# A change to a kernel

A Trainium2 kernel in raw Bass. Each change is traced through the code before it is run; then its result is given, and at the end why.

## The inputs

From the reference program:

~~~python
kernel_name = 'mk_dlrm_tower_d1_rec_r8_5de726'
~~~

The reference program's inputs, by name, type and shape:

~~~text
dense_ctx: float32 [1024, 16]
ids: int32 [1024, 32]
tbl_0: float32 [125000, 64]
tbl_1: float32 [125000, 64]
tbl_2: float32 [12500, 64]
tbl_3: float32 [1250, 64]
tbl_4: float32 [1000, 64]
tbl_5: float32 [1000, 64]
tbl_6: float32 [12500, 64]
tbl_7: float32 [1000, 64]
tbl_8: float32 [1250, 64]
tbl_9: float32 [1250, 64]
tbl_10: float32 [125000, 64]
tbl_11: float32 [12500, 64]
tbl_12: float32 [1250, 64]
tbl_13: float32 [1000, 64]
tbl_14: float32 [12500, 64]
tbl_15: float32 [1250, 64]
tbl_16: float32 [1250, 64]
tbl_17: float32 [1250, 64]
tbl_18: float32 [1000, 64]
tbl_19: float32 [1250, 64]
tbl_20: float32 [1250, 64]
tbl_21: float32 [1250, 64]
tbl_22: float32 [1250, 64]
tbl_23: float32 [1000, 64]
tbl_24: float32 [1000, 64]
tbl_25: float32 [1000, 64]
tbl_26: float32 [1250, 64]
tbl_27: float32 [12500, 64]
tbl_28: float32 [12500, 64]
tbl_29: float32 [1250, 64]
tbl_30: float32 [12500, 64]
tbl_31: float32 [1250, 64]
W_top1: float32 [512, 512]
b_top1: float32 [512]
W_top2: float32 [512, 256]
b_top2: float32 [256]
W_top3: float32 [256, 1]
L0_rec_kernel: float32 [64, 496, 64]
~~~

## The kernel

This version passes the check below. Lines that stand in the diff are not repeated here, as marked.

~~~python
from contextlib import ExitStack
import numpy as np
import concourse.bass as bass
from concourse import mybir
F32 = mybir.dt.float32
F32R = mybir.dt.float32r
I32 = mybir.dt.int32
ALU = mybir.AluOpType
ACT = mybir.ActivationFunctionType
P = 128
BATCH, FIELDS, EMBED, DENSE = 1024, 32, 64, 16
HIDDEN1, HIDDEN2 = 512, 256
HALVES = 2
HB = BATCH // HALVES
# ... lines 15 to 88 stand in the diff
        def sb(name, shape, dt=F32):
            return ctx.enter_context(nc.sbuf_tensor(name, shape, dt))
        def pb(name, shape):
            return ctx.enter_context(nc.psum_tensor(name, shape, F32))
        def sem(name):
# ... lines 94 to 100 stand in the diff
        w2_sb = sb("w2_sb", [P, MT1, HIDDEN2])
        w3_sb = sb("w3_sb", [P, MT2])
        gathered = sb("gathered", [P, G_RING, SUBS, P])
# ... lines 104 to 123 stand in the diff
        couple_gathered = [sem(f"couple_gathered{i}") for i in range(G_RING)]
        k_loaded = [sem(f"k_loaded{i}") for i in range(K_RING)]
# ... lines 126 to 131 stand in the diff
        k_lo_by_dve = sem("k_lo_by_dve")
        k_lo_by_pool = sem("k_lo_by_pool")
        block_done = sem("block_done")
# ... lines 135 to 149 stand in the diff
            sp.dma_start(ids_sb[:, :, :], ids.rearrange("(p t) f -> p t f", p=P)).then_inc(ids_loaded, 16)
            def load_weights(n):
                if n >= K_RING:
                    last = sum(LOADS[n - K_RING]) - 1
                    sp.wait_ge(k_hi_ready, last + 1)
                    sp.wait_ge(k_lo_by_dve, lo_count(last, False))
                    if lo_count(last, True):
# ... lines 157 to 163 stand in the diff
            def move_lo(n):
                sp.wait_ge(emb_lo, n + 1)
                sp.dma_start(split[EMBED:P, n % E_RING, 0, :].bitcast(F32), couple_lo[0:EMBED, n % 2, :].bitcast(F32))\
# ... lines 167 to 183 stand in the diff
            sp.dma_start(w2_sb[:, :, :], w2.rearrange("(g p) n -> p g n", p=P)).then_inc(head_loaded, 16)
            sp.dma_start(w3_sb[:, :], w3).then_inc(head_loaded, 16)
            sp.dma_start(b1_sb[:, :], b1).then_inc(head_loaded, 16)
            sp.dma_start(b2_sb[:, :], b2).then_inc(head_loaded, 16)
            for x in range(NPASS):
# ... lines 189 to 211 stand in the diff
                    for t in range(SUBS):
                        f = 2 * m + s
                        pool.indirect_dma_start(
                            gathered[:, n % G_RING, t, s * EMBED:(s + 1) * EMBED], None, tables[f],
                            bass.IndirectOffsetOnAxis(ap=ids_sb[:, h * SUBS + t, f:f + 1], axis=0),
                        ).then_inc(couple_gathered[n % G_RING], 16)
            def split_lo(s):
                load, at = LOAD_OF[s]
                pool.wait_ge(k_hi_ready, s + 1)
                pool.tensor_tensor(k_lo[:, s % S_RING, :], k_raw[:, load % K_RING, at, :],
                                   k_hi[:, s % S_RING, :].bitcast(F32), ALU.subtract).then_inc(k_lo_by_pool, 1)
            pool.wait_ge(ids_loaded, 16)
# ... lines 224 to 230 stand in the diff
        def _(act):
            def split_hi(s):
# ... lines 233 to 283 stand in the diff
                load, at = LOAD_OF[s]
                dve.wait_ge(k_hi_ready, s + 1)
# ... lines 286 to 329 stand in the diff
                for n in COUPLES_AT[x]:
                    if n >= DIRECT:
# ... lines 332 to 343 stand in the diff
                    pe.wait_ge(emb_lo, n + 1)
                else:
# ... lines 346 to 434 stand in the diff
        "dense_rows": dense,
        "k_blocks": k_blocks.reshape(EMBED, -1),
        "w1": get["W_top1"][order.ravel()],
        "b1": get["b_top1"].reshape(MT1, P).T,
        "w2": get["W_top2"],
# ... lines 440 to 446 stand in the diff
    nc = bacc.Bacc("TRN2", target_bir_lowering=False, num_devices=1)
    aps = {name[3:]: nc.dram_tensor(name, a.shape, mybir.dt.from_np(a.dtype), kind="ExternalInput").ap()
           for name, a in arrays.items()}
    y = nc.dram_tensor("out_y", (BATCH, 1), F32, kind="ExternalOutput").ap()
    tables = [aps.pop(f"tbl_{f}") for f in range(FIELDS)]
    interaction_tower(nc, tables=tables, y=y, **aps)
    r = run_bass_kernel_spmd(nc, [arrays], core_ids=[0])
    return r.results[0]["out_y"]
~~~

## The check

Each version is built for the chip and then run in the instruction-level simulator with its race detector on. The run must end, and the outputs must be finite and agree with the reference within bounds. A version can fail by a data race, a semaphore race, a deadlock, NaN or inf, wrong values, a read of memory that it has not written, or a refusal by the build. The simulator fills memory that was never written with NaN and refuses most reads of bytes that still belong to an earlier tile. The race detector takes semaphore waits and drains, with what follows from them, as order. Queue order serves between TensorE's matmuls and transposes, except in the row-tile case below; on another engine it does not order a compute instruction's write after an earlier compute instruction's read, whatever the distance. It also counts as data races, when nothing orders them, two engines on one PSUM bank and 32-partition quadrant, reads included; two matmuls from different row tiles of one tiling mode into one bank and quadrant; and two Pool instructions in which different Q7 cores both read or both write the same 16 partitions, the cores being counted from each operand's start partition. A wait on an engine's compute instruction covers its earlier compute instructions. Most reads of SBUF or PSUM bytes last written under another tensor's name are refused, padding included.

## Change 1, to the kernel above

~~~diff
--- before.py
+++ after.py
@@ -15,74 +15,85 @@
 SUBS = HB // P
 TILES = BATCH // P
 COUPLES = FIELDS // 2
-BLOCKS = [(j, m) for j in range(1, FIELDS) for m in range((j + 1) // 2)]
+MIXED = 2
+def block_list():
+    blocks = []
+    for m in range(COUPLES):
+        even, odd = 2 * m, 2 * m + 1
+        whole = m - m % 2
+        for j in (even, odd):
+            blocks += [(j, 2 * c, 2 * c + 1, c, m) for c in range(whole)]
+            if m % 2 and j == even:
+                blocks.append((j, 2 * m - 2, 2 * m - 1, m - 1, m))
+        if m % 2:
+            blocks.append((odd, even, odd - 2, COUPLES, m))
+            blocks.append((even - 2, odd, odd - 2, COUPLES + 1, m))
+    return blocks
+BLOCKS = block_list()
 NBLK = len(BLOCKS)
 QUAD = 4
 QUADS = NBLK // QUAD
+NPASS = HALVES * QUADS
 GROUP_QUADS = P // (2 * QUAD)
-GROUPS = QUADS // GROUP_QUADS
+GROUPS = -(-QUADS // GROUP_QUADS)
+SEL_WIDTH = 2 * GROUP_QUADS - 2 + 32
 MT1, MT2 = HIDDEN1 // P, HIDDEN2 // P
-K_RING, S_RING, E_RING, G_RING, Y_RING, B_RING = 3, 6, 4, 8, 4, 5
-LOAD_AHEAD, HI_AHEAD, LO_AHEAD = 8, 3, 2
+K_RING, S_RING, E_RING, G_RING, Y_RING, B_RING = 3, 6, 4, 7, 4, 3
+LOAD_AHEAD, HI_AHEAD, LO_AHEAD = 7, 3, 2
 CHUNK_QUADS = 4
-SHARED_COUPLES = 10
-SHARED_FROM = SHARED_COUPLES ** 2 // QUAD
-PASSES = [(h, q) for h in range(HALVES) for q in range(SHARED_FROM)]
-ALONE = len(PASSES)
-PASSES += [(h, q) for q in range(SHARED_FROM, QUADS) for h in range(HALVES)]
-NPASS = len(PASSES)
-def split_of(x):
-    return x if x < ALONE else ALONE + (x - ALONE) // HALVES
-SPLITS = [q for x, (h, q) in enumerate(PASSES) if x < ALONE or h == 0]
-FIRST_PASS = [next(x for x in range(NPASS) if split_of(x) == s) for s in range(len(SPLITS))]
-LAST_PASS = [max(x for x in range(NPASS) if split_of(x) == s) for s in range(len(SPLITS))]
-LOADS = [(first, min(CHUNK_QUADS, end - first))
-         for start, end in ((0, SHARED_FROM), (SHARED_FROM, ALONE), (ALONE, len(SPLITS)))
-         for first in range(start, end, CHUNK_QUADS)]
-LOAD_OF = [(n, s - first) for n, (first, count) in enumerate(LOADS) for s in range(first, first + count)]
-ORDER = [(h, m) for h in range(HALVES) for m in range(SHARED_COUPLES)]
-ORDER += [(h, m) for m in range(SHARED_COUPLES, COUPLES) for h in range(HALVES)]
-NCOUPLE = len(ORDER)
-def used_by(n):
-    h, m = ORDER[n]
-    blocks = [QUAD * x + c for x, (ph, q) in enumerate(PASSES) if ph == h
-              for c in range(QUAD) if BLOCKS[QUAD * q + c][0] // 2 == m]
-    return blocks[0] // QUAD, blocks[-1] // QUAD, blocks[-1] + 1
-USED_BY = [used_by(n) for n in range(NCOUPLE)]
+LOADS = [(h * QUADS + first, min(CHUNK_QUADS, QUADS - first)) for h in range(HALVES)
+         for first in range(0, QUADS, CHUNK_QUADS)]
+LOAD_OF = [(n, x - first) for n, (first, count) in enumerate(LOADS) for x in range(first, first + count)]
+NEEDED = [next((b for b, block in enumerate(BLOCKS) if block[4] == m), 0) for m in range(COUPLES)]
+NEEDED_TO = [max(b for b, block in enumerate(BLOCKS) if block[0] // 2 == m) + 1 for m in range(COUPLES)]
+NCOUPLE = HALVES * COUPLES
 DIRECT = 6
-COUPLE_AHEAD, COUPLE_AHEAD_B = 3, 4
+COUPLE_AHEAD, AHEAD_B = 3, {0: 9, 1: 6, 2: 5, 3: 3, 4: 4, 5: 4, 6: 4, 7: 4}
 def couple_pass(n):
-    ahead = 0 if n < DIRECT else COUPLE_AHEAD_B if n < 2 * SHARED_COUPLES else COUPLE_AHEAD
-    at = USED_BY[n][0] - ahead
-    return max(at, couple_pass(n - 1) if n else 0, USED_BY[n - E_RING][1] if n >= E_RING else 0)
+    h, m = divmod(n, COUPLES)
+    ahead = 0 if n < DIRECT else AHEAD_B.get(m, COUPLE_AHEAD) if h else COUPLE_AHEAD
+    at = [h * QUADS + NEEDED[m] // QUAD - ahead, couple_pass(n - 1) if n else 0]
+    if n >= E_RING:
+        ph, pm = divmod(n - E_RING, COUPLES)
+        at.append((ph * NBLK + NEEDED_TO[pm] - 1) // QUAD)
+    return max(at)
 COUPLES_AT = [[n for n in range(NCOUPLE) if couple_pass(n) == x] for x in range(NPASS)]
+MIXES = [(h, m) for h in range(HALVES) for m in range(1, COUPLES, 2)]
+MIX_AHEAD = 2
+def mixed_done(h, m):
+    return h * NBLK + NEEDED[m - 1] if m > 1 else 0
+def mix_pass(h, m):
+    first = next(b for b, block in enumerate(BLOCKS) if block[3] >= COUPLES and block[4] == m)
+    at = [h * QUADS + first // QUAD - MIX_AHEAD, couple_pass(h * COUPLES + m)]
+    if mixed_done(h, m):
+        at.append((mixed_done(h, m) - 1) // QUAD + 1)
+    return max(at)
 def moved_count(n):
     return sum(k >= DIRECT for k in range(n % E_RING, n + 1, E_RING))
-G0, G1, G2 = 20, 2.5, 60
-L1, L2, L3 = 30, 3, 90
+A1, A2, A3, A4, AE = 16, 70, 84, 96, 3
+GATHER_FROM, GATHER_EVERY, LATE = 20, 3.75, 2.5
+def lo_by_pool(x):
+    return x >= A4 or (A1 <= x < A2 or A3 <= x) and x % AE == 0
+def lo_count(x, pool):
+    return sum(lo_by_pool(k) == pool for k in range(x + 1))
 def gather_pass(n):
-    pace = int(G0 + G1 * (n - 2 * SHARED_COUPLES + 6)) if n >= 2 * SHARED_COUPLES - 6 else 0
+    pace = int(GATHER_FROM + GATHER_EVERY * (n - 11)) if n >= 11 else 0
+    if pace > A2:
+        pace = int(A2 + (pace - A2) * LATE / GATHER_EVERY)
     return max(pace, couple_pass(n - G_RING) + 1 if n >= G_RING else 0)
 GATHERS_AT = [[n for n in range(NCOUPLE) if gather_pass(n) == x] for x in range(NPASS)]
-def lo_by_pool(s):
-    x = FIRST_PASS[s]
-    return x >= L3 or x >= L1 and s % L2 == 0
-def lo_count(s, pool):
-    return sum(lo_by_pool(k) == pool for k in range(s + 1))
-def splits_at(x, ahead):
-    return [s for s, first in enumerate(FIRST_PASS) if max(first - ahead, 0) == x]
-FILLED = [(x, h, q // GROUP_QUADS) for x, (h, q) in enumerate(PASSES) if q % GROUP_QUADS == GROUP_QUADS - 1]
-FILLED_INDEX = {(h, g): i for i, (_, h, g) in enumerate(FILLED)}
+def prepared_at(x, ahead):
+    return range(0 if x == 0 else x + ahead, min(x + ahead + 1, NPASS))
+FILLED = [(h * QUADS + min(GROUP_QUADS * (g + 1), QUADS) - 1, h, g) for h in range(HALVES) for g in range(GROUPS)]
 def pair_index(i, j):
     return i * (2 * FIELDS - i - 1) // 2 + j - i - 1
 def z_row(b, s):
     g, r = divmod(b, GROUP_QUADS * QUAD)
     return g, 32 * (r % QUAD) + 2 * (r // QUAD) + s
-LONE = [b for b, (j, m) in enumerate(BLOCKS) if 2 * m + 1 == j]
-PIECES = [("l1", h, n) for h in range(HALVES) for n in range(MT1)]
-PIECES += [("l2", h, n) for h in range(HALVES) for n in range(MT2)]
-PIECES += [("l3", h, 0) for h in range(HALVES)]
-PIECE = {piece: i for i, piece in enumerate(PIECES)}
+FREE_ROWS = [(GROUPS - 1, 32 * c + 2 * (QUADS % GROUP_QUADS), 32 - 2 * (QUADS % GROUP_QUADS)) for c in range(QUAD)]
+PIECES = [("l1", n) for n in range(MT1)] + [("l2", n) for n in range(MT2)] + [("l3", 0)]
+HEAD_QUADS = [2, 3, 4, 5, 7, 8, 10]
+HEAD_AT = {QUADS + at: i for i, at in enumerate(HEAD_QUADS)}
 def interaction_tower(nc, ids, tables, dense_rows, k_blocks, w1, b1, w2, b2, w3, ident, selector, y):
     ctx = ExitStack()
     with ctx:
@@ -94,7 +105,7 @@
             return ctx.enter_context(nc.semaphore(name))
         ids_sb = sb("ids_sb", [P, TILES, FIELDS], I32)
         ident_sb = sb("ident_sb", [P, P])
-        sel_sb = sb("sel_sb", [P, GROUP_QUADS, 32])
+        sel_sb = sb("sel_sb", [P, SEL_WIDTH])
         b1_sb = sb("b1_sb", [P, MT1])
         b2_sb = sb("b2_sb", [P, MT2])
         w1_sb = sb("w1_sb", [P, GROUPS, HIDDEN1])
@@ -104,20 +115,19 @@
         k_raw = sb("k_raw", [P, K_RING, CHUNK_QUADS, QUAD * P])
         k_hi = sb("k_hi", [P, S_RING, QUAD * P], F32R)
         k_lo = sb("k_lo", [P, S_RING, QUAD * P], F32R)
-        emb = sb("emb", [P, HALVES, COUPLES, HB])
+        emb = sb("emb", [P, HALVES, COUPLES + MIXED, HB])
         split = sb("split", [P, E_RING, 2, HB], F32R)
         couple_hi = sb("couple_hi", [P, 2, HB], F32R)
         couple_lo = sb("couple_lo", [P, 2, HB], F32R)
         prod = sb("prod", [P, Y_RING, 2, HB])
-        z_sb = sb("z_sb", [P, HALVES, GROUPS, HB])
-        y_sb = sb("y_sb", [P, HALVES, SUBS])
-        h1_sb = prod[:, :, :, :].rearrange("p (h a) b n -> p h (a b) n", h=HALVES)
-        h2_sb = k_raw[:, 0, :, :].rearrange("p (h t) n -> p h t n", h=HALVES)
-        bil = pb("bil", [P, B_RING, HB])
-        z_ps = [pb(f"z_ps{h}", [P, HB]) for h in range(HALVES)]
-        couple_ps = pb("couple_ps", [P, HB])
-        l1_banks = [bil[:, i, :] for i in range(B_RING)] + [couple_ps[:, :], z_ps[0][:, :], z_ps[1][:, :]]
-        head_banks = l1_banks + l1_banks[:len(PIECES) - len(l1_banks)]
+        z_sb = sb("z_sb", [P, GROUPS, HB])
+        h1_sb = sb("h1_sb", [P, MT1, HB])
+        h2_sb = sb("h2_sb", [P, MT2, HB])
+        y_sb = sb("y_sb", [P, TILES])
+        bil = [pb(f"bil{i}", [P, 2, HB]) for i in range(B_RING)]
+        z_ps = pb("z_ps", [P, HB])
+        side_ps = pb("side_ps", [P, HB])
+        bil_banks = [bil[i // 2][:, i % 2, :] for i in range(2 * B_RING)]
         ids_loaded = sem("ids_loaded")
         consts_loaded = sem("consts_loaded")
         head_loaded = sem("head_loaded")
@@ -126,6 +136,7 @@
         couple_transposed = sem("couple_transposed")
         emb_kept = sem("emb_kept")
         emb_hi = sem("emb_hi")
+        mixed_kept = sem("mixed_kept")
         emb_lo = sem("emb_lo")
         emb_moved = [sem(f"emb_moved{i}") for i in range(E_RING)]
         k_hi_ready = sem("k_hi_ready")
@@ -135,15 +146,10 @@
         duo_multiplied = sem("duo_multiplied")
         pass_reduced = sem("pass_reduced")
         z_copied = sem("z_copied")
-        dense_placed = [sem(f"dense_placed{i}") for i in range(len(FILLED))]
+        dense_placed = sem("dense_placed")
         head_done = sem("head_done")
         head_kept = sem("head_kept")
         y_stored = sem("y_stored")
-        def wait_lo(engine, s):
-            if lo_by_pool(s):
-                engine.wait_ge(k_lo_by_pool, lo_count(s, True))
-            else:
-                engine.wait_ge(k_lo_by_dve, lo_count(s, False))
         block = ctx.enter_context(nc.Block())
         @block.sync
         def _(sp):
@@ -157,7 +163,7 @@
                         sp.wait_ge(k_lo_by_pool, lo_count(last, True))
                 first, count = LOADS[n]
                 width = QUAD * P
-                src = k_blocks[:, SPLITS[first] * width:(SPLITS[first] + count) * width]
+                src = k_blocks[:, first % QUADS * width:(first % QUADS + count) * width]
                 for d in range(2):
                     dst = k_raw[d * EMBED:(d + 1) * EMBED, n % K_RING, 0:count, :].rearrange("p q n -> p (q n)")
                     sp.dma_start(dst, src).then_inc(k_loaded[n % K_RING], 16)
@@ -167,17 +173,16 @@
                   .then_inc(emb_moved[n % E_RING], 16)
                 sp.dma_start(split[0:EMBED, n % E_RING, 1, :].bitcast(F32), couple_lo[EMBED:P, n % 2, :].bitcast(F32))\
                   .then_inc(emb_moved[n % E_RING], 16)
-            def place_dense(i):
-                _, h, g = FILLED[i]
-                sp.wait_ge(z_copied, i + 1)
-                for f, b in enumerate(LONE):
-                    zg, row = z_row(b, 1)
-                    if zg == g:
-                        sp.dma_start(z_sb[row:row + 1, h, g, :], dense_rows[f:f + 1, h * HB:(h + 1) * HB])\
-                          .then_inc(dense_placed[i], 16)
+            def place_dense(h):
+                sp.wait_ge(z_copied, (h + 1) * GROUPS)
+                f = 0
+                for g, row, rows in FREE_ROWS:
+                    sp.dma_start(z_sb[row:row + rows, g, :], dense_rows[f:f + rows, h * HB:(h + 1) * HB])\
+                      .then_inc(dense_placed, 16)
+                    f += rows
             load_weights(0)
             sp.dma_start(ident_sb[:, :], ident).then_inc(consts_loaded, 16)
-            sp.dma_start(sel_sb[:, :, :], selector.rearrange("p (k c) -> p k c", c=32)).then_inc(consts_loaded, 16)
+            sp.dma_start(sel_sb[:, :], selector).then_inc(consts_loaded, 16)
             load_weights(1)
             load_weights(2)
             sp.dma_start(w1_sb[:, :, :], w1.rearrange("(g p) n -> p g n", p=P)).then_inc(head_loaded, 16)
@@ -189,23 +194,19 @@
                 for n in COUPLES_AT[x]:
                     if n >= DIRECT:
                         move_lo(n)
-                for i, (last, _, _) in enumerate(FILLED):
-                    if last + 2 == x:
-                        place_dense(i)
+                if x == QUADS + 1:
+                    place_dense(0)
                 for n, (first, _) in enumerate(LOADS):
-                    if n >= K_RING and FIRST_PASS[first] - LOAD_AHEAD == x:
+                    if n >= K_RING and first - LOAD_AHEAD == x:
                         load_weights(n)
-            for i, (last, _, _) in enumerate(FILLED):
-                if last + 2 >= NPASS:
-                    place_dense(i)
-            sp.wait_ge(head_kept, len(PIECES))
-            sp.dma_start(y.rearrange("(p t) o -> p (t o)", p=P), y_sb[:, :, :].rearrange("p h t -> p (h t)"))\
-              .then_inc(y_stored, 16)
+            place_dense(HALVES - 1)
+            sp.wait_ge(head_kept, HALVES * len(PIECES))
+            sp.dma_start(y.rearrange("(p t) o -> p (t o)", p=P), y_sb[:, :]).then_inc(y_stored, 16)
             sp.wait_ge(y_stored, 16)
         @block.gpsimd
         def _(pool):
             def gather_couple(n):
-                h, m = ORDER[n]
+                h, m = divmod(n, COUPLES)
                 if n >= G_RING:
                     pool.wait_ge(couple_transposed, n - G_RING + 1)
                 for s in range(2):
@@ -224,7 +225,7 @@
             for x in range(NPASS):
                 for n in GATHERS_AT[x]:
                     gather_couple(n)
-                for s in splits_at(x, LO_AHEAD):
+                for s in prepared_at(x, LO_AHEAD):
                     if lo_by_pool(s):
                         split_lo(s)
         @block.scalar
@@ -233,51 +234,70 @@
                 load, at = LOAD_OF[s]
                 act.wait_ge(k_loaded[load % K_RING], 32 * (load // K_RING + 1))
                 if s >= S_RING:
-                    act.wait_ge(block_done, QUAD * (LAST_PASS[s - S_RING] + 1))
+                    act.wait_ge(block_done, QUAD * (s - S_RING + 1))
                 act.activation(k_hi[:, s % S_RING, :], k_raw[:, load % K_RING, at, :], ACT.Copy)\
                    .then_inc(k_hi_ready, 1)
             def keep_couple(n):
-                h, m = ORDER[n]
+                h, m = divmod(n, COUPLES)
                 act.wait_ge(couple_transposed, n + 1)
                 if n >= E_RING:
-                    act.wait_ge(block_done, USED_BY[n - E_RING][2])
+                    ph, pm = divmod(n - E_RING, COUPLES)
+                    act.wait_ge(block_done, ph * NBLK + NEEDED_TO[pm])
                 if n < DIRECT:
-                    act.activation(emb[:, h, m, :], couple_ps[:, :], ACT.Copy).then_inc(emb_kept, 1)
+                    act.activation(emb[:, h, m, :], side_ps[:, :], ACT.Copy).then_inc(emb_kept, 1)
                 else:
-                    act.activation(emb[:, h, m, :], couple_ps[:, :], ACT.Copy)
+                    act.activation(emb[:, h, m, :], side_ps[:, :], ACT.Copy)
                     act.wait_ge(emb_lo, n - 1)
-                    act.activation(couple_hi[:, n % 2, :], couple_ps[:, :], ACT.Copy).then_inc(emb_kept, 1)
-                act.activation(split[0:EMBED, n % E_RING, 0, :], couple_ps[0:EMBED, :], ACT.Copy)
-                act.activation(split[EMBED:P, n % E_RING, 1, :], couple_ps[EMBED:P, :], ACT.Copy).then_inc(emb_hi, 1)
+                    act.activation(couple_hi[:, n % 2, :], side_ps[:, :], ACT.Copy).then_inc(emb_kept, 1)
+                act.activation(split[0:EMBED, n % E_RING, 0, :], side_ps[0:EMBED, :], ACT.Copy)
+                act.activation(split[EMBED:P, n % E_RING, 1, :], side_ps[EMBED:P, :], ACT.Copy).then_inc(emb_hi, 1)
+            def mix(h, m):
+                if mixed_done(h, m):
+                    act.wait_ge(duo_multiplied, (mixed_done(h, m) + 1) // 2)
+                act.wait_ge(emb_kept, h * COUPLES + m + 1)
+                for i in range(MIXED):
+                    act.activation(emb[0:EMBED, h, COUPLES + i, :], emb[i * EMBED:(i + 1) * EMBED, h, m, :], ACT.Copy)
+                for i in range(MIXED):
+                    last = act.activation(emb[EMBED:P, h, COUPLES + i, :], emb[EMBED:P, h, m - 1, :], ACT.Copy)
+                last.then_inc(mixed_kept, 1)
             def copy_z(i):
                 last, h, g = FILLED[i]
                 act.wait_ge(pass_reduced, last + 1)
-                act.activation(z_sb[:, h, g, :], z_ps[h][:, :], ACT.Copy).then_inc(z_copied, 1)
+                if h:
+                    act.wait_ge(head_done, (h - 1) * len(PIECES) + MT1)
+                act.activation(z_sb[:, g, :], z_ps[:, :], ACT.Copy).then_inc(z_copied, 1)
+            def keep_head(h, i, bank):
+                act.wait_ge(head_done, h * len(PIECES) + i + 1)
+                layer, n = PIECES[i]
+                if layer == "l1":
+                    out = act.activation(h1_sb[:, n, :], bank, ACT.Relu, bias=b1_sb[:, n:n + 1])
+                elif layer == "l2":
+                    out = act.activation(h2_sb[:, n, :], bank, ACT.Relu, bias=b2_sb[:, n:n + 1])
+                else:
+                    out = act.activation(y_sb[:, h * SUBS:(h + 1) * SUBS], bank[:, 0:SUBS], ACT.Copy)
+                out.then_inc(head_kept, 1)
             for x in range(NPASS):
-                for s in splits_at(x, HI_AHEAD):
-                    if x == 0:
+                if x == 0:
+                    for s in prepared_at(x, HI_AHEAD):
                         split_hi(s)
                 for n in COUPLES_AT[x]:
                     keep_couple(n)
-                for s in splits_at(x, HI_AHEAD):
-                    if x > 0:
+                for h, m in MIXES:
+                    if mix_pass(h, m) == x:
+                        mix(h, m)
+                if x > 0:
+                    for s in prepared_at(x, HI_AHEAD):
                         split_hi(s)
                 for i, (last, _, _) in enumerate(FILLED):
                     if last + 1 == x:
                         copy_z(i)
-            for i, (last, _, _) in enumerate(FILLED):
-                if last + 1 >= NPASS:
-                    copy_z(i)
-            act.wait_ge(head_loaded, 16 * 5)
-            for i, (layer, h, n) in enumerate(PIECES):
-                act.wait_ge(head_done, i + 1)
-                if layer == "l1":
-                    out = act.activation(h1_sb[:, h, n, :], head_banks[i], ACT.Relu, bias=b1_sb[:, n:n + 1])
-                elif layer == "l2":
-                    out = act.activation(h2_sb[:, h, n, :], head_banks[i], ACT.Relu, bias=b2_sb[:, n:n + 1])
-                else:
-                    out = act.activation(y_sb[:, h, :], head_banks[i][:, 0:SUBS], ACT.Copy)
-                out.then_inc(head_kept, 1)
+                if x == QUADS:
+                    act.wait_ge(head_loaded, 16 * 5)
+                if x in HEAD_AT:
+                    keep_head(0, HEAD_AT[x], side_ps[:, :])
+            copy_z(len(FILLED) - 1)
+            for i in range(len(PIECES)):
+                keep_head(HALVES - 1, i, bil_banks[i % len(bil_banks)])
         @block.vector
         def _(dve):
             def split_lo(s):
@@ -286,44 +306,46 @@
                 dve.tensor_tensor(k_lo[:, s % S_RING, :], k_raw[:, load % K_RING, at, :],
                                   k_hi[:, s % S_RING, :].bitcast(F32), ALU.subtract).then_inc(k_lo_by_dve, 1)
             def split_couple(n):
-                h, m = ORDER[n]
+                h, m = divmod(n, COUPLES)
                 dve.wait_ge(emb_hi, n + 1)
                 dve.tensor_tensor(split[EMBED:P, n % E_RING, 0, :], emb[0:EMBED, h, m, :],
                                   split[0:EMBED, n % E_RING, 0, :].bitcast(F32), ALU.subtract)
                 dve.tensor_tensor(split[0:EMBED, n % E_RING, 1, :], emb[EMBED:P, h, m, :],
                                   split[EMBED:P, n % E_RING, 1, :].bitcast(F32), ALU.subtract).then_inc(emb_lo, 1)
             def split_couple_for_dma(n):
-                h, m = ORDER[n]
+                h, m = divmod(n, COUPLES)
                 dve.wait_ge(emb_kept, n + 1)
                 if moved_count(n - 2):
                     dve.wait_ge(emb_moved[(n - 2) % E_RING], 32 * moved_count(n - 2))
                 dve.tensor_tensor(couple_lo[:, n % 2, :], emb[:, h, m, :],
                                   couple_hi[:, n % 2, :].bitcast(F32), ALU.subtract).then_inc(emb_lo, 1)
             def multiply(d):
-                h, q = PASSES[d // 2]
-                (ja, ma), (jb, mb) = BLOCKS[QUAD * q + d % 2 * 2:QUAD * q + d % 2 * 2 + 2]
-                bank = 2 * d % B_RING
+                h, b = divmod(2 * d, NBLK)
+                (_, _, _, ta, _), (_, _, _, tb, last_couple) = BLOCKS[b:b + 2]
                 dve.wait_ge(block_done, 2 * d + 2)
                 if d >= Y_RING:
                     dve.wait_ge(pass_reduced, (d - Y_RING) // 2 + 1)
-                dve.wait_ge(emb_kept, ORDER.index((h, jb // 2)) + 1)
-                out = prod[:, d % Y_RING, :, :]
-                if mb > ma and bank + 1 < B_RING:
-                    dve.tensor_tensor(out, bil[:, bank:bank + 2, :], emb[:, h, ma:mb + 1:mb - ma, :], ALU.mult)\
+                dve.wait_ge(emb_kept, h * COUPLES + last_couple + 1)
+                if max(ta, tb) >= COUPLES:
+                    mixed = [block[4] for block in BLOCKS[b:b + 2] if block[3] >= COUPLES][-1]
+                    dve.wait_ge(mixed_kept, (h * COUPLES + mixed + 1) // 2)
+                out, duo = prod[:, d % Y_RING, :, :], bil[d % B_RING]
+                if tb > ta:
+                    dve.tensor_tensor(out, duo[:, :, :], emb[:, h, ta:tb + 1:tb - ta, :], ALU.mult)\
                        .then_inc(duo_multiplied, 1)
                 else:
-                    dve.tensor_tensor(out[:, 0, :], bil[:, bank, :], emb[:, h, ma, :], ALU.mult)
-                    dve.tensor_tensor(out[:, 1, :], bil[:, (bank + 1) % B_RING, :], emb[:, h, mb, :], ALU.mult)\
+                    dve.tensor_tensor(out[:, 0, :], duo[:, 0, :], emb[:, h, ta, :], ALU.mult)
+                    dve.tensor_tensor(out[:, 1, :], duo[:, 1, :], emb[:, h, tb, :], ALU.mult)\
                        .then_inc(duo_multiplied, 1)
             for x in range(NPASS):
-                for s in splits_at(x, LO_AHEAD):
+                for s in prepared_at(x, LO_AHEAD):
                     if x == 0 and not lo_by_pool(s):
                         split_lo(s)
                 for n in COUPLES_AT[x]:
                     if n < DIRECT:
                         split_couple(n)
                 multiply(2 * x)
-                for s in splits_at(x, LO_AHEAD):
+                for s in prepared_at(x, LO_AHEAD):
                     if x > 0 and not lo_by_pool(s):
                         split_lo(s)
                 multiply(2 * x + 1)
@@ -332,12 +354,15 @@
                         split_couple_for_dma(n)
         @block.tensor
         def _(pe):
-            def transpose_couple(n):
+            def transpose_couple(x, n):
                 pe.wait_ge(couple_gathered[n % G_RING], 16 * 2 * SUBS * (n // G_RING + 1))
                 if n:
                     pe.wait_ge(emb_hi, n)
+                tiles = sum(at < x for at in HEAD_AT)
+                if tiles:
+                    pe.wait_ge(head_kept, tiles)
                 for t in range(SUBS):
-                    last = pe.transpose(couple_ps[:, t * P:(t + 1) * P], gathered[:, n % G_RING, t, :], ident_sb[:, :])
+                    last = pe.transpose(side_ps[:, t * P:(t + 1) * P], gathered[:, n % G_RING, t, :], ident_sb[:, :])
                 last.then_inc(couple_transposed, 1)
             def wait_moving(n):
                 if n < DIRECT:
@@ -346,89 +371,105 @@
                     pe.wait_ge(emb_hi, n + 1)
                     pe.wait_ge(emb_moved[n % E_RING], 32 * moved_count(n))
             def bilinear(x, c):
-                h, q = PASSES[x]
-                s, b = split_of(x), QUAD * x + c
-                j, _ = BLOCKS[QUAD * q + c]
-                n = ORDER.index((h, j // 2))
+                b = QUAD * x + c
+                h, hb = divmod(b, NBLK)
+                j = BLOCKS[hb][0]
+                n = h * COUPLES + j // 2
                 if c == 0:
-                    wait_lo(pe, s)
-                if c == 0 or BLOCKS[QUAD * q + c - 1][0] // 2 != j // 2:
+                    if lo_by_pool(x):
+                        pe.wait_ge(k_lo_by_pool, lo_count(x, True))
+                    else:
+                        pe.wait_ge(k_lo_by_dve, lo_count(x, False))
+                if hb == 0 or BLOCKS[hb - 1][0] // 2 != j // 2:
                     wait_moving(n)
-                if b >= B_RING:
-                    pe.wait_ge(duo_multiplied, (b - B_RING) // 2 + 1)
-                moving = split[:, n % E_RING, j % 2, :]
+                if b % 2 == 0 and b >= 2 * B_RING:
+                    pe.wait_ge(duo_multiplied, b // 2 - B_RING + 1)
+                out, moving = bil[b // 2 % B_RING][:, b % 2, :], split[:, n % E_RING, j % 2, :]
                 cols = slice(c * P, (c + 1) * P)
-                pe.matmul(bil[:, b % B_RING, :], k_hi[:, s % S_RING, cols], moving, start=True, stop=False)
-                pe.matmul(bil[:, b % B_RING, :], k_lo[:, s % S_RING, cols], moving, start=False, stop=True)\
-                  .then_inc(block_done, 1)
+                pe.matmul(out, k_hi[:, x % S_RING, cols], moving, start=True, stop=False)
+                pe.matmul(out, k_lo[:, x % S_RING, cols], moving, start=False, stop=True).then_inc(block_done, 1)
             def reduce_pass(x):
-                h, q = PASSES[x]
+                h, q = divmod(x, QUADS)
                 group, k = divmod(q, GROUP_QUADS)
                 pe.wait_ge(duo_multiplied, 2 * x + 2)
-                if k == 0 and group:
-                    pe.wait_ge(z_copied, FILLED_INDEX[h, group - 1] + 1)
+                if k == 0 and x:
+                    pe.wait_ge(z_copied, h * GROUPS + group)
                 for c in range(QUAD):
-                    last = pe.matmul(z_ps[h][32 * c:32 * (c + 1), :], sel_sb[:, k, :],
+                    last = pe.matmul(z_ps[32 * c:32 * (c + 1), :], sel_sb[:, SEL_WIDTH - 32 - 2 * k:SEL_WIDTH - 2 * k],
                                      prod[:, (2 * x + c // 2) % Y_RING, c % 2, :],
-                                     start=k == 0, stop=k == GROUP_QUADS - 1, tile_position=(0, 32 * c))
+                                     start=k == 0, stop=k == GROUP_QUADS - 1 or q == QUADS - 1, tile_position=(0, 32 * c))
                 last.then_inc(pass_reduced, 1)
+            def head(h, i, bank):
+                layer, n = PIECES[i]
+                pe.wait_ge(head_kept, h * len(PIECES) + i)
+                if layer == "l1":
+                    pe.wait_ge(dense_placed, 16 * len(FREE_ROWS) * (h + 1))
+                    for g in range(GROUPS):
+                        last = pe.matmul(bank, w1_sb[:, g, n * P:(n + 1) * P], z_sb[:, g, :],
+                                         start=g == 0, stop=g == GROUPS - 1)
+                elif layer == "l2":
+                    for g in range(MT1):
+                        last = pe.matmul(bank, w2_sb[:, g, n * P:(n + 1) * P], h1_sb[:, g, :],
+                                         start=g == 0, stop=g == MT1 - 1)
+                else:
+                    outputs(bank)
+                    return
+                last.then_inc(head_done, 1)
+            def outputs(bank):
+                for t in range(SUBS):
+                    for g in range(MT2):
+                        last = pe.matmul(bank[:, t:t + 1], h2_sb[:, g, t * P:(t + 1) * P], w3_sb[:, g:g + 1],
+                                         start=g == 0, stop=g == MT2 - 1)
+                last.then_inc(head_done, 1)
             pe.wait_ge(consts_loaded, 32)
             for x in range(NPASS):
                 for n in COUPLES_AT[x]:
-                    transpose_couple(n)
+                    transpose_couple(x, n)
                 for c in range(QUAD):
                     bilinear(x, c)
                 if x:
                     reduce_pass(x - 1)
+                if x == QUADS:
+                    pe.wait_ge(head_loaded, 16 * 5)
+                if x in HEAD_AT:
+                    pe.wait_ge(emb_hi, sum(len(couples) for couples in COUPLES_AT[:x + 1]))
+                    head(0, HEAD_AT[x], side_ps[:, :])
             reduce_pass(NPASS - 1)
             pe.wait_ge(duo_multiplied, 2 * NPASS)
-            pe.wait_ge(emb_hi, NCOUPLE)
-            pe.wait_ge(head_loaded, 16 * 5)
-            for h in range(HALVES):
-                for g in range(GROUPS):
-                    i = FILLED_INDEX[h, g]
-                    pe.wait_ge(z_copied, len(FILLED) if h else i + 1)
-                    pe.wait_ge(dense_placed[i], 16 * sum(z_row(b, 1)[0] == g for b in LONE))
-                    for n in range(MT1):
-                        last = pe.matmul(head_banks[PIECE["l1", h, n]], w1_sb[:, g, n * P:(n + 1) * P],
-                                         z_sb[:, h, g, :], start=g == 0, stop=g == GROUPS - 1)
-                        if g == GROUPS - 1:
-                            last.then_inc(head_done, 1)
-            for h in range(HALVES):
-                for n in range(MT2):
-                    i = PIECE["l2", h, n]
-                    for g in range(MT1):
-                        pe.wait_ge(head_kept, max(PIECE["l1", h, g], i - len(l1_banks)) + 1)
-                        last = pe.matmul(head_banks[i], w2_sb[:, g, n * P:(n + 1) * P], h1_sb[:, h, g, :],
-                                         start=g == 0, stop=g == MT1 - 1)
-                    last.then_inc(head_done, 1)
-            for h in range(HALVES):
-                i = PIECE["l3", h, 0]
-                pe.wait_ge(head_kept, PIECE["l2", h, MT2 - 1] + 1)
-                for t in range(SUBS):
-                    for g in range(MT2):
-                        last = pe.matmul(head_banks[i][:, t:t + 1], h2_sb[:, h, g, t * P:(t + 1) * P],
-                                         w3_sb[:, g:g + 1], start=g == 0, stop=g == MT2 - 1)
+            done = (HALVES - 1) * len(PIECES)
+            for g in range(GROUPS):
+                pe.wait_ge(z_copied, (HALVES - 1) * GROUPS + g + 1)
+                if g == GROUPS - 1:
+                    pe.wait_ge(dense_placed, 16 * len(FREE_ROWS) * HALVES)
+                for n in range(MT1):
+                    last = pe.matmul(bil_banks[n], w1_sb[:, g, n * P:(n + 1) * P], z_sb[:, g, :],
+                                     start=g == 0, stop=g == GROUPS - 1)
+                    if g == GROUPS - 1:
+                        last.then_inc(head_done, 1)
+            for n in range(MT2):
+                for g in range(MT1):
+                    pe.wait_ge(head_kept, done + g + 1)
+                    last = pe.matmul(bil_banks[MT1 + n], w2_sb[:, g, n * P:(n + 1) * P], h1_sb[:, g, :],
+                                     start=g == 0, stop=g == MT1 - 1)
                 last.then_inc(head_done, 1)
+            pe.wait_ge(head_kept, done + MT1 + MT2)
+            outputs(bil_banks[0])
 def kernel(**inputs):
     import concourse.bacc as bacc
     from concourse.bass_utils import run_bass_kernel_spmd
     get = {k: np.asarray(v) for k, v in inputs.items()}
     k = get["L0_rec_kernel"]
-    k_blocks = np.zeros((EMBED, NBLK, 2, EMBED), k.dtype)
-    for b, (j, m) in enumerate(BLOCKS):
-        for s in range(2):
-            if 2 * m + s < j:
-                k_blocks[:, b, s] = k[:, pair_index(2 * m + s, j)]
-    order = np.zeros((GROUPS, P), np.int64)
-    for b, (j, m) in enumerate(BLOCKS):
-        for s in range(2):
-            i = 2 * m + s
-            order[z_row(b, s)] = pair_index(i, j) if i < j else FIELDS * (FIELDS - 1) // 2 + LONE.index(b)
-    selector = np.zeros((P, GROUP_QUADS, 32), np.float32)
-    for n in range(GROUP_QUADS):
-        for s in range(2):
-            selector[s * EMBED:(s + 1) * EMBED, n, 2 * n + s] = 1.0
+    k_blocks = np.empty((EMBED, NBLK, 2, EMBED), k.dtype)
+    order = np.full((GROUPS, P), -1, np.int64)
+    for b, (j, above, below, _, _) in enumerate(BLOCKS):
+        for s, i in enumerate((above, below)):
+            pair = pair_index(min(i, j), max(i, j))
+            k_blocks[:, b, s] = k[:, pair] if i < j else k[:, pair].T
+            order[z_row(b, s)] = pair
+    order[order < 0] = FIELDS * (FIELDS - 1) // 2 + np.arange(DENSE)
+    selector = np.zeros((P, SEL_WIDTH), np.float32)
+    for s in range(2):
+        selector[s * EMBED:(s + 1) * EMBED, SEL_WIDTH - 32 + s] = 1.0
     dense = get["dense_ctx"].reshape(P, TILES, DENSE).transpose(2, 1, 0).reshape(DENSE, BATCH)
     arrays = {
         "ids": get["ids"],
@@ -440,7 +481,7 @@
         "b2": get["b_top2"].reshape(MT2, P).T,
         "w3": get["W_top3"].reshape(MT2, P).T,
         "ident": np.eye(P, dtype=np.float32),
-        "selector": selector.reshape(P, -1),
+        "selector": selector,
     }
     arrays |= {f"tbl_{f}": get[f"tbl_{f}"] for f in range(FIELDS)}
     arrays = {f"in_{name}": np.ascontiguousarray(a) for name, a in arrays.items()}
~~~

### Trace

1. The diff in order.
   - Constants: BLOCKS becomes 5-tuples (j, above, below, emb tile, couple needed). LOADS, NEEDED, couple/gather/mix schedules, FREE_ROWS and HEAD_AT are new or redefined. G_RING 8 to 7, B_RING 5 single banks to 3 duos.
   - Buffers: `sel_sb` [P, SEL_WIDTH], `emb` with 2 extra tiles, single `z_sb`, own `h1_sb`, `h2_sb`. PSUM: three `bil{i}`, `z_ps`, `side_ps`.
   - Semaphores: `mixed_kept` added, `dense_placed` now single.
   - SP: load source, `place_dense`, tail. ACT: `mix`, `copy_z`, `keep_head`. DVE: `multiply`. PE: `transpose_couple`, `bilinear`, `reduce_pass`, `head`, tail. Host: k_blocks, order, selector.

2. Block count. Even m gives 2m blocks. Odd m gives 2(m-1)+1+2 = 2m+1. Summed over 0..15: 240 + 8 = 248. Pairs: 248*2 = 496 = 32*31/2, so no slot is wasted. QUADS = 62, NPASS = 124, GROUP_QUADS = 16, GROUPS = 4, with 14 quads in the last. For m=1: j=2 gives (2,0,1,0,1); j=3 gives no whole blocks; then (3,2,1,16,1) and (0,3,1,17,1). Pairs are 01? Couple 0 has no blocks, and (0,1) must come from somewhere: the list holds 02, 12, 23, 13, 03, 01. The last block has j=0, above=3, below=1, so 03 and 01. Complete.

3. For m=3: whole=2, so j=6 takes couples 0,1, then (6,4,5,2,3); j=7 takes couples 0,1; then (7,6,5,16,3) and (4,7,5,17,3). Pairs 67, 57, 47, 45 are covered. Even m=2: j=4,5 with couples 0,1; pair 45 comes from m=3. The transpose `k[:, pair].T` handles i>j: sum over a,b of e_j[a] K[b,a] e_i[b] is right, given k laid out (EMBED, pair, EMBED).

4. Mixed tiles. Tile 16 must hold `even` on partitions 0-63 and `odd-2` on 64-127; tile 17 `odd` and `odd-2`. `mix` copies `emb[i*EMBED:...,m]` into the lower half (even, then odd) and `emb[EMBED:P, m-1]` into the upper. ACT reads at partition 64 and writes at partition 0, one input, the same 64-lane shift that DVE's `split_couple` output already uses. The values match.

5. Block order within m=1: [(2,..,0),(3,..16),(0,..17)] puts j//2 as 1,1,0. NEEDED[0]: no block has couple 0, so default 0. NEEDED_TO[0] = last j in {0,1}, which is block 2, +1 = 3. NEEDED[1]=0, NEEDED_TO[1]=2. Couple 2 from block 3: 4 blocks 3..6, then m=3 starts at 7 with 7 blocks 7..13, the last (4,...) at 13 using couple 2 moving. So NEEDED_TO[2]=14, NEEDED_TO[3]=13.

6. Is the moving wait right at block 2, where j//2 returns to 0? `wait_moving(0)` is called on each change; counts are cumulative and remain satisfied. At block 13, n=2 with split slot 2. Slot 2 is reused by couple 6, whose `keep_couple` waits block_done 14. For n≥DIRECT, `wait_moving` repeated on `emb_moved[n % E_RING]` with cumulative counts stays satisfied, since reuse waits for the old use.

7. Does NEEDED[m] order couples with capacity? Couple n needs couple n-4 finished. m=4 start is block 14; needs couple 0 done by block 3. `multiply` on a block with couple m reads emb tiles below m, all kept earlier by `emb_kept` cumulative wait on `last_couple`, except that mixed blocks read tiles 16 and 17, covered by the wait on `mixed_kept`. In a duo (first, second), the second's couple is at least the first's, so the wait covers both.

8. Could `couple_pass` exceed the first use? Couple m+4 waits on NEEDED_TO[m]. For m even, NEEDED_TO[m] is the end of couple m+1's section; couple m+4 begins after m+2 and m+3, each at least 2m+4 blocks later. Second half: n=16, ph,pm = (0,12); NEEDED_TO[12] is the end of section 13, block 13's sum: sections 0..13 hold 182+7=189. Pass (189-1)//4=47. Couple 17 → pm 13, NEEDED_TO 188. n=18 → pm 14, NEEDED_TO 248, pass 61; n=19 → 247, pass 61, by monotonicity 61. Half-1 couple 2 is needed at block 251, pass 62. keep_couple(18) runs at ACT pass 61 waiting block_done 248, that is, PE's pass 61 finished.

9. Does that cycle? In PE pass 61, `transpose_couple` for 18 and 19 comes before the bilinears of pass 61. Transposing 19 waits `emb_hi ≥ 19`, meaning keep_couple(18) complete, which waits block_done 248, produced by PE's own pass 61 bilinears after that transpose. The question is whether n=19 sits in pass 61. For h=1, m=3: at = 62 + NEEDED[3]//4 - AHEAD_B[3] = 62 + 7//4 - 3 = 60; prior max(couple_pass(18)). couple_pass(18): 62+3//4-5=57, and (0*248+NEEDED_TO[14]-1)//4 = 247//4 = 61. So couple_pass(18)=61 and couple_pass(19)=61 if NEEDED_TO[14] is really 248.

10. Check NEEDED_TO[14]. The last block of section 15 is (even-2, odd, odd-2, 17, 15) with even=30, so j=28 and j//2=14. Index 247, so NEEDED_TO[14]=248. NEEDED_TO[15]: block 246 has j=31, so 247. Couple 18: n-E_RING = 14, so `act.wait_ge(block_done, 248)`. Couple 19: pm=15, (247-1)//4 = 61.

11. Order on PE at x=61: `for n in COUPLES_AT[x]` runs transpose_couple(18), then transpose_couple(19), before `bilinear(61, c)`. PE cannot reach `bilinear(61, 0)` until transpose 19 has its `pe.wait_ge(emb_hi, 19)`. ACT's `keep_couple(18)` issues `act.wait_ge(block_done, 248)` before any copy, and its `.then_inc(emb_hi, 1)` is the nineteenth. PE has done 61 passes, so block_done stands at 244. Neither side can move: emb_hi stays at 18.

12. Could another increment free it? `block_done` is incremented only by `bilinear`, and `emb_hi` only at the end of `keep_couple`. Both are one per call, so no.

13. Do earlier passes hold the same shape? Couples 0 and 1 share pass 0 without a ring wait. Couple 4 is in pass 14//4=3, waiting block_done 3, and 5 in pass 5, waiting 2. Couples 6 and 7 fall in passes 33//4-3=5 and 45//4-3=8, waiting 14 and 13. Couples 16 and 17 need 189 and 188. Pass for 16: max(62-9, 47)=53; for 17: max(62-6, 46)=56. These close. Step 8's pass 47 was only the ring's bound; pass 61 for 18 stands.

14. Space, since the sum is near the limit, in bytes per partition: emb 73728, k_raw 24576, k_hi and k_lo 24576, split 16384, prod 16384, gathered 14336, couple_hi/lo 8192, w1 8192, z 8192, h1 8192, w2 4096, h2 4096, ids 1024, ident 512, sel 62*4=248, and w3, b1, b2, y 64. Total 212792 against 208 KiB = 212992; with the small tensors padded to 32 bytes it is 212864. It fits. The Trainium skill's SBUF page gives about 208 KiB usable after the descriptor scratch. PSUM: 3*2+1+1 = 8 banks, full but legal.

15. `mix` at start: pass 0 waits emb_kept 2, and `multiply(0)` waits mixed_kept 1 and emb_kept 2; PE transposes 0 and 1 before. No cycle. For m=3, `duo_multiplied` ≥ (3+1)//2=2 covers blocks 1 and 2, the last readers of tiles 16 and 17. Dense rows: 4 columns of 32-28=4 free rows, 16 in all, equal to DENSE. These close.

16. Weighing: space, pairing and mixed tiles hold. The cycle at pass 61 is fixed by queue order on PE and ACT and is met on every schedule: PE waits for emb_hi 19, ACT for block_done 248. No race found before it. The forecast is a deadlock near the end of the first half.

Verdict before the run: it deadlocks (chance of passing: 5 in 100).

### Result

The version was refused by the build.

~~~text
AssertionError: ran out of SBUF while allocating tensor y_sb (dt.float32[128, 8]); need 32B, have 0B (base=229344, top=229344)
  line 493, in kernel: interaction_tower(nc, tables=tables, y=y, **aps)
  line 126, in interaction_tower: y_sb = sb("y_sb", [P, TILES])
  line 101, in sb: return ctx.enter_context(nc.sbuf_tensor(name, shape, dt))
~~~

## Trying a fix

Allocating `y_sb` needs 32 bytes at base 229344, and top is also 229344. Step 14's rows, padded to 32 bytes, come to 212864 with `y_sb`, 212832 without. So allocation likely began at 16512, above a plain 16 KiB scratch, leaving 212832 up to top: short by exactly one slot. The change's own `h1_sb` and `h2_sb`, formerly views, with the larger `emb`, use up the space. A repair must free 32 bytes without aliasing live data: `b1_sb` (16 bytes) and `b2_sb` (8) each fill a padded slot and fit in one, while a smaller ring would alter the pipeline. Behind the refusal stands the cycle of steps 9 to 11: `couple_pass` bounds couple n by n - 4's last use, but `transpose_couple` also needs `keep_couple(n - 1)`, hence n - 5's last use in an earlier pass.

~~~diff
--- before.py
+++ after.py
@@ -57,4 +57,7 @@
         ph, pm = divmod(n - E_RING, COUPLES)
         at.append((ph * NBLK + NEEDED_TO[pm] - 1) // QUAD)
+    if n > E_RING:
+        ph, pm = divmod(n - E_RING - 1, COUPLES)
+        at.append((ph * NBLK + NEEDED_TO[pm] - 1) // QUAD + 1)
     return max(at)
 COUPLES_AT = [[n for n in range(NCOUPLE) if couple_pass(n) == x] for x in range(NPASS)]
@@ -107,6 +110,7 @@
         ident_sb = sb("ident_sb", [P, P])
         sel_sb = sb("sel_sb", [P, SEL_WIDTH])
-        b1_sb = sb("b1_sb", [P, MT1])
-        b2_sb = sb("b2_sb", [P, MT2])
+        biases = sb("biases", [P, MT1 + MT2])
+        b1_sb = biases[:, 0:MT1]
+        b2_sb = biases[:, MT1:MT1 + MT2]
         w1_sb = sb("w1_sb", [P, GROUPS, HIDDEN1])
         w2_sb = sb("w2_sb", [P, MT1, HIDDEN2])
~~~

The shared bias tensor takes 24 bytes in one slot, so `y_sb` should start at 229312 and end exactly at top. The new bound moves only couple 19, from pass 61 to 62; its first use is block 255 in pass 63. Pass 61 can then finish block 248 and release couple 18. Couple 20 shares pass 62 but couple 19 waits only for block_done 247. The risks are the zero slack, resting on 32-byte padding, and a hidden race elsewhere in the large change. Chance of passing: 82 in 100.

The patched version passed the check.

The run confirms that the SBUF total fits once the biases share a slot, and the check passes; the patched version was not run on a chip. The patch cures both faults for the check, though no run tested the `couple_pass` hunk alone. It gives up one pass of couple 19's lead, and the SBUF has no slack left.

In the forecast, "finish block 248" should read block 247, which brings `block_done` to 248. "couple 19 waits only for block_done 247" is false: `keep_couple(19)` also waits for `couple_transposed` 20 and `emb_lo` 18.

## Why change 1 failed

The rule is the allocator's: a tensor must end at or below its top. Before the change, `h1_sb` and `h2_sb` were views and took no space of their own.

The second rule: a wait can never pass when its release, through another in-order queue, needs work that is queued behind that same wait. The old ring term, `USED_BY[n - E_RING][1]`, had no bound for couple n - 5 either; the old schedule passed without it.

On a chip. The build refuses this version, so no program exists and nothing reaches a chip.

The trace in hindsight. Step 14 went wrong: "It fits." Its sum is correct, but it took the skill's approximate 208 KiB as an exact 212992 B and closed on a margin of 128 B. It assumed that the allocator reserves nothing beyond the 16 KiB scratch. The printed shapes already put the total within 128 B of an approximate limit; the exact bound needs the allocator's own rule.

The cycle in steps 9 to 12 survives a recount, but no run showed it: the build refused the version first, and the first version to run already had the new bound. Steps 9 to 11 hold. Step 16 repeated that space holds and so forecast the deadlock, although a build refusal precedes any run.

The patched version does not have that cycle. Couple 18 stays in pass 61 and couple 19 moves to pass 62, so the tensor queue issues the bilinears of pass 61 before it waits for `emb_hi` 19.

To carry over. When a change turns views into separate tensors or adds tiles and the SBUF sum lands within a few hundred bytes of the skill's approximate 208 KiB, treat the fit as open. Rank a build refusal ahead of any fault that needs the program to run.
